# Start-up reorder: layer norm ahead of the table build, x and weight loads spread over three queues, early part of aggT cleared on the scalar engine

A Trainium2 kernel in raw Bass, reviewed for correctness before it was run.

## The reference

~~~python
import numpy as np
import jax
import jax.numpy as jnp
def _softmax(x, axis=-1):
    return jax.nn.softmax(x, axis=axis)
def _gelu(x):
    return jax.nn.gelu(x, approximate=True)
def _silu(x):
    return jax.nn.silu(x)
def _sigmoid(x):
    return jax.nn.sigmoid(x)
def _layernorm(x, axis=-1, eps=1e-05):
    m = jnp.mean(x, axis=axis, keepdims=True)
    v = jnp.var(x, axis=axis, keepdims=True)
    return (x - m) / jnp.sqrt(v + eps)
def _scatter_add(tgt, idx, src, axis=0):
    return tgt.at[idx].add(src)
def _segment_sum(src, seg, n):
    return jax.ops.segment_sum(src, seg, n)
kernel_name = 'mk_gnn_preln_d1_gnn_r8_ce9d1a'
def setup_inputs(seed: int=0):
    np.random.seed(seed)
    _w = jnp.asarray
    def _rec_inputs():
        import jax
        import jax.numpy as jnp
        _gk = jax.random.key(seed)
        x = -0.0006008 + 1.001 * jax.random.normal(jax.random.fold_in(_gk, 1), (12500, 128), jnp.float32)
        src = jax.random.randint(jax.random.fold_in(_gk, 2), (200000,), 0, 12500, jnp.int32)
        dst = jnp.minimum((12500 * jax.random.uniform(jax.random.fold_in(_gk, 3), (200000,)) ** 2.0).astype(jnp.int32), 99999)
        _o = jnp.argsort(dst, stable=True)
        src = src[_o]
        dst = dst[_o]
        edge_attr_64 = 0.000167468 + 1.0002 * jax.random.normal(jax.random.fold_in(_gk, 11), (200000, 64), jnp.float32)
        return (x, src, dst, edge_attr_64)
    x, src, dst, edge_attr_64 = _rec_inputs()
    def _L0_gnn_setup():
        import jax, jax.numpy as jnp
        import numpy as np
        N_NODES = 2500
        N_EDGES = 80000
        HIDDEN = 128
        EDGE_DIM = 64
        def _gru_cell(m, h, Wih, Whh, bih, bhh):
            gi = m @ Wih.T + bih
            gh = h @ Whh.T + bhh
            i_r, i_z, i_n = jnp.split(gi, 3, axis=-1)
            h_r, h_z, h_n = jnp.split(gh, 3, axis=-1)
            r = jax.nn.sigmoid(i_r + h_r)
            z = jax.nn.sigmoid(i_z + h_z)
            n = jnp.tanh(i_n + r * h_n)
            return (1.0 - z) * n + z * h
        def _dmpnn_layer(x, src, dst, edge_attr, W_msg, Wih, Whh, bih, bhh):
            n_nodes = x.shape[0]
            msg = jnp.concatenate([x[src], edge_attr], axis=-1) @ W_msg.T
            agg = jax.ops.segment_sum(msg, dst, num_segments=n_nodes)
            return _gru_cell(agg, x, Wih, Whh, bih, bhh)
        key = jax.random.key(seed)
        ks = jax.random.split(key, 16)
        s_h = 1.0 / np.sqrt(HIDDEN)
        s_m = 1.0 / np.sqrt(HIDDEN + EDGE_DIM)
        return {'x': jax.random.normal(ks[0], (N_NODES, HIDDEN), jnp.float32), 'edge_index': jax.random.randint(ks[1], (2, N_EDGES), 0, N_NODES, jnp.int64), 'edge_attr': jax.random.normal(ks[2], (N_EDGES, EDGE_DIM), jnp.float32), 'W_msg1': jax.random.normal(ks[3], (HIDDEN, HIDDEN + EDGE_DIM), jnp.float32) * s_m, 'Wih1': jax.random.normal(ks[4], (3 * HIDDEN, HIDDEN), jnp.float32) * s_h, 'Whh1': jax.random.normal(ks[5], (3 * HIDDEN, HIDDEN), jnp.float32) * s_h, 'bih1': jnp.zeros((3 * HIDDEN,), jnp.float32), 'bhh1': jnp.zeros((3 * HIDDEN,), jnp.float32), 'W_msg2': jax.random.normal(ks[6], (HIDDEN, HIDDEN + EDGE_DIM), jnp.float32) * s_m, 'Wih2': jax.random.normal(ks[7], (3 * HIDDEN, HIDDEN), jnp.float32) * s_h, 'Whh2': jax.random.normal(ks[8], (3 * HIDDEN, HIDDEN), jnp.float32) * s_h, 'bih2': jnp.zeros((3 * HIDDEN,), jnp.float32), 'bhh2': jnp.zeros((3 * HIDDEN,), jnp.float32)}
    _L0_gnn_all = _L0_gnn_setup()
    _L0_gnn_in = {k: v for k, v in _L0_gnn_all.items() if k in ('W_msg1', 'Wih1', 'Whh1', 'bih1', 'bhh1', 'W_msg2', 'Wih2', 'Whh2', 'bih2', 'bhh2')}
    del _L0_gnn_all
    return {'x': x, 'src': src, 'dst': dst, 'edge_attr_64': edge_attr_64, 'L0_gnn_W_msg1': _L0_gnn_in['W_msg1'], 'L0_gnn_Wih1': _L0_gnn_in['Wih1'], 'L0_gnn_Whh1': _L0_gnn_in['Whh1'], 'L0_gnn_bih1': _L0_gnn_in['bih1'], 'L0_gnn_bhh1': _L0_gnn_in['bhh1'], 'L0_gnn_W_msg2': _L0_gnn_in['W_msg2'], 'L0_gnn_Wih2': _L0_gnn_in['Wih2'], 'L0_gnn_Whh2': _L0_gnn_in['Whh2'], 'L0_gnn_bih2': _L0_gnn_in['bih2'], 'L0_gnn_bhh2': _L0_gnn_in['bhh2']}
def reference(x, src, dst, edge_attr_64, L0_gnn_W_msg1, L0_gnn_Wih1, L0_gnn_Whh1, L0_gnn_bih1, L0_gnn_bhh1, L0_gnn_W_msg2, L0_gnn_Wih2, L0_gnn_Whh2, L0_gnn_bih2, L0_gnn_bhh2):
    import jax
    import jax.numpy as jnp
    def _L0_gnn_ref(x, edge_index, edge_attr, W_msg1, Wih1, Whh1, bih1, bhh1, W_msg2, Wih2, Whh2, bih2, bhh2):
        import jax, jax.numpy as jnp
        import numpy as np
        N_NODES = 2500
        N_EDGES = 80000
        HIDDEN = 128
        EDGE_DIM = 64
        def _gru_cell(m, h, Wih, Whh, bih, bhh):
            gi = m @ Wih.T + bih
            gh = h @ Whh.T + bhh
            i_r, i_z, i_n = jnp.split(gi, 3, axis=-1)
            h_r, h_z, h_n = jnp.split(gh, 3, axis=-1)
            r = jax.nn.sigmoid(i_r + h_r)
            z = jax.nn.sigmoid(i_z + h_z)
            n = jnp.tanh(i_n + r * h_n)
            return (1.0 - z) * n + z * h
        def _dmpnn_layer(x, src, dst, edge_attr, W_msg, Wih, Whh, bih, bhh):
            n_nodes = x.shape[0]
            msg = jnp.concatenate([x[src], edge_attr], axis=-1) @ W_msg.T
            agg = jax.ops.segment_sum(msg, dst, num_segments=n_nodes)
            return _gru_cell(agg, x, Wih, Whh, bih, bhh)
        src, dst = (edge_index[0], edge_index[1])
        x = _dmpnn_layer(x, src, dst, edge_attr, W_msg1, Wih1, Whh1, bih1, bhh1)
        x = _dmpnn_layer(x, src, dst, edge_attr, W_msg2, Wih2, Whh2, bih2, bhh2)
        return x
    edge_index = jnp.stack([src, dst])
    h = jnp.maximum(_layernorm(x, axis=-1), 0.0)
    x = x + _L0_gnn_ref(h, edge_index, edge_attr_64, L0_gnn_W_msg1, L0_gnn_Wih1, L0_gnn_Whh1, L0_gnn_bih1, L0_gnn_bhh1, L0_gnn_W_msg2, L0_gnn_Wih2, L0_gnn_Whh2, L0_gnn_bih2, L0_gnn_bhh2)
    return x
_drawn_inputs = setup_inputs
def setup_inputs(seed=0):
    import zlib
    import numpy as np
    out = dict(_drawn_inputs(seed))
    spreads = {'L0_gnn_bih1': (0.0, 0.1),
     'L0_gnn_bhh1': (0.0, 0.352),
     'L0_gnn_bih2': (0.0, 0.426),
     'L0_gnn_bhh2': (0.0, 0.614)}
    factors = {}
    for name, (base, spread) in spreads.items():
        noise = np.random.default_rng([zlib.crc32(name.encode()), seed]).standard_normal(out[name].shape)
        drawn = base * np.exp(spread * noise) if base else spread * noise
        out[name] = jnp.asarray(drawn.astype(out[name].dtype))
    for name, factor in factors.items():
        out[name] = (out[name] * factor).astype(out[name].dtype)
    return out
~~~

## The kernel before

This version passed the check below.

Parts that the change does not touch are left out, as marked.

~~~python
from contextlib import ExitStack
import concourse.bass as bass
from concourse import mybir
F32 = mybir.dt.float32
BF16 = mybir.dt.bfloat16
I32 = mybir.dt.int32
U32 = mybir.dt.uint32
ALU = mybir.AluOpType
ACT = mybir.ActivationFunctionType
AX = mybir.AxisListType
P = 128
TILES = 4
RING = 6
IDX_RING = 2
WIN = 80
XWIN = 128
XSHIFT = 7
XAT = 256
QUART = 125
NQ = 2
CHUNK = NQ * QUART
LN_C = 2
LN_T = LN_C * NQ
X_LOADS = (1, 2, 2, 5, 5, 5, 5)
EPS = 1e-5
MAGIC = 12582912.0
ITERS = 13
SUBS = 4
SLOTS = SUBS * RING
ROT = 2
W = 5
BT = RING * TILES
VC = BT * W
PACK = 6
PACKS = BT // PACK
SLICES = 8
OFF = 1000.0
AHEAD = 2 * RING
def build(nc, x, src, dst, edge_attr, weights, h_table, x1_table, out):
    N, H = x.shape
    E, D = edge_attr.shape
    GROUP = P * TILES
    FULL = E // GROUP
    REST = (E - FULL * GROUP) // TILES
    GROUPS = FULL + 1
    CHUNKS = N // CHUNK
    NT = N // QUART
    LN_STEPS = CHUNKS // LN_C
    DENSE = ITERS * RING
    STEPS = ITERS * SUBS
    assert FULL == DENSE + STEPS * RING and 0 < REST < P and E == FULL * GROUP + REST * TILES
    assert N == CHUNKS * CHUNK and H == P and sum(X_LOADS) == LN_STEPS and CHUNKS < 64
    ORDERED = (GROUPS, GROUPS - DENSE)
    x_starts = [sum(X_LOADS[:i]) for i in range(len(X_LOADS))]
    COLS = N + XWIN
    SROWS = 98
    SCOLS = 4
    NSTAT = SROWS * SCOLS
    assert NSTAT >= GROUPS and NSTAT - GROUPS < SROWS
    NTILE = ITERS * BT
    TROWS = 104
    TCOLS = NTILE // TROWS
# ... lines 63 to 65 left out
    HS = max(b - a for a, b in zip(slice_at, slice_at[1:]))
    PARTS = ((0, 112), (112, QUART))
    ctx = ExitStack()
    with ctx:
        def sb(name, shape, dt=F32):
            return ctx.enter_context(nc.sbuf_tensor(name, shape, dt))
        def sem(name):
            return ctx.enter_context(nc.semaphore(name))
# ... lines 74 to 145 left out
        NE = TCOLS * P
# ... lines 147 to 172 left out
        CLEAR_EARLY = room[0]
# ... lines 174 to 180 left out
        def bank(name):
            return ctx.enter_context(nc.psum_tensor(name, [P, 512], F32))
# ... lines 183 to 212 left out
        tiles_turned = sem("tiles_turned")
        tables_ready = sem("tables_ready")
        w_turned = sem("w_turned")
        w_kept = sem("w_kept")
        b_turned = sem("b_turned")
        bias_ready = sem("bias_ready")
        ln_stats = sem("ln_stats")
        ln_aggr = sem("ln_aggr")
        ln_std = sem("ln_std")
        ln_rstd = sem("ln_rstd")
        ln_shift = sem("ln_shift")
        ln_relu = sem("ln_relu")
        h_stored = sem("h_stored")
        agg_zeroed = sem("agg_zeroed")
        sums_zeroed = sem("sums_zeroed")
        rel_ready = sem("rel_ready")
        onehot_ready = sem("onehot_ready")
        group_summed = sem("group_summed")
        window_added = sem("window_added")
        rel_x_ready = sem("rel_x_ready")
        x_onehot_ready = sem("x_onehot_ready")
        x_summed = sem("x_summed")
        x_added = sem("x_added")
        pack_hot = sem("pack_hot")
        pack_built = sem("pack_built")
        pack_kept = sem("pack_kept")
        slice_done = sem("slice_done")
# ... lines 240 to 289 left out
        TAIL = (GROUPS - 1, GROUPS - 1 - DENSE)
# ... lines 291 to 299 left out
        def block_of(layer, it):
            return it + layer * ITERS
        def over_groups(eng, n_done, group):
            def one(g, parts, sent):
                n = eng.value_load(extra_i[0:1, bass.ds(g, 1)], min_val=0, max_val=N)
# ... lines 305 to 311 left out
            one(FULL, REST, True)
        def over_blocks(eng, block):
            with eng.Fori(0, ITERS) as it:
                n = eng.value_load(npass_i[0:1, bass.ds(it, 1)], min_val=0, max_val=N)
                with eng.If(n > 0):
                    block(it, n)
        def overflow(eng, body):
            any_over = eng.value_load(over_i[0:1, 0:1], min_val=0, max_val=1)
            with eng.If(any_over > 0):
                body()
        def ready_chunks(eng, step, chunk):
            low = eng.value_load(ready_i[0:1, bass.ds(step, 1)], min_val=0, max_val=CHUNKS)
            high = eng.value_load(ready_i[0:1, bass.ds(step + 1, 1)], min_val=0, max_val=CHUNKS)
            with eng.If(low < high):
                with eng.Fori(low, high) as i:
                    chunk(i)
        def last_chunks(eng, chunk):
            low = eng.value_load(ready_i[0:1, STEPS:STEPS + 1], min_val=0, max_val=CHUNKS)
            with eng.If(low < CHUNKS):
# ... lines 331 to 338 left out
        def edges(a, g, parts):
            w = a.shape[1] if len(a.shape) == 2 else 1
            flat = a if w == 1 else a.rearrange("e d -> (e d)")
            if parts == P:
# ... lines 343 to 345 left out
        def nodes(a, c):
            v = a.rearrange("(c p q) f -> c p (q f)", p=QUART, q=NQ)
            return v[bass.ds(c, 1), :, :].rearrange("o p k -> p (o k)")
        def by_node(a):
            return a.rearrange("(c p q) f -> p c (q f)", p=QUART, q=NQ)
        def hr_chunks(first, last):
            return hr[:, first * NQ:last * NQ, :].rearrange("p (c q) f -> p c (q f)", q=NQ)
        def cols(t, c):
            return t[:, bass.ds(c * CHUNK, CHUNK)]
        def halves(a):
            return a.rearrange("p (n q) -> p q n", q=NQ)
        def row_pairs(a):
            return a.rearrange("p q f -> p (q f)")
        def packed_cols(sl):
            return (slice_at[sl + 1] - slice_at[sl]) * W
        ctx.enter_context(nc.allow_non_contiguous_dma("edge groups are 16 bytes to a partition"))
        block = ctx.enter_context(nc.Block())
        @block.sync
        def _(sp):
            head = (SCOLS - 1) * SROWS * GROUP
            sp.dma_start(dst_rows[:, 0:SCOLS - 1, :],
                         dst[0:head].rearrange("(k p j) -> p k j", p=SROWS, j=GROUP)).then_inc(dst_rows_loaded, 16)
            more = FULL - (SCOLS - 1) * SROWS
            sp.dma_start(dst_rows[0:more, SCOLS - 1, :],
                         dst[head:FULL * GROUP].rearrange("(p j) -> p j", j=GROUP)).then_inc(dst_rows_loaded, 16)
            for p in range(more, SROWS):
                sp.dma_start(dst_rows[p:p + 1, SCOLS - 1, :],
                             dst[E - GROUP:E].rearrange("(o j) -> o j", o=1)).then_inc(dst_rows_loaded, 16)
            for a, to in ((dst, t_dst), (src, t_src)):
                sp.dma_start(to, a[0:NTILE * P].rearrange("(k p e) -> p k e", p=TROWS, e=P)).then_inc(tiles_loaded, 16)
            for k in (0, 1, 2, 4, 6):
                first, last = x_starts[k] * LN_C, (x_starts[k] + X_LOADS[k]) * LN_C
                for a, b in PARTS:
                    sp.dma_start(hr_chunks(first, last)[a:b], by_node(x)[a:b, first:last, :]).then_inc(x_loaded[k], 16)
            def load_edges(layer, it, q, gi, ai):
                r = q % RING
                g = it * RING + ai if gi is None else gathered(it, gi)
                if layer == 0:
                    sp.dma_start(attr[:, r, :, :].rearrange("p j d -> p (j d)"),
                                 edges(edge_attr, g, P)).then_inc(attr_loaded[r], 16)
                sp.dma_start(dst_in[:, r, :], edges(dst, g, P)).then_inc(dst_loaded[r], 16)
            def load_idx(it, gi):
                i, r = gi // RING % IDX_RING, gi % RING
                g = gathered(it, gi)
                if not isinstance(g, int):
                    g = nc.s_assert_within(g, 0, FULL - 1,
# ... lines 392 to 411 left out
            for layer in range(2):
# ... lines 413 to 419 left out
                if layer == 0:
                    for i in range(LN_STEPS):
                        sp.wait_ge(ln_relu, i + 1)
                        for a, b in PARTS:
                            sp.dma_start(by_node(h_table)[a:b, i * LN_C:(i + 1) * LN_C, :],
                                         hr_chunks(i * LN_C, (i + 1) * LN_C)[a:b]).then_inc(h_stored, 16)
                else:
                    sp.wait_ge(out_stored, 16 * CHUNKS)
                    for k in range(SUBS):
                        first, last = (CHUNKS * k + 2) // SUBS, (CHUNKS * (k + 1) + 2) // SUBS
                        for a, b in PARTS:
                            sp.dma_start(hr_chunks(first, last)[a:b],
                                         by_node(x1_table)[a:b, first:last, :]).then_inc(hr_loaded[k], 16)
                with sp.Fori(0, ITERS) as it:
                    with sp.If(it > 0):
# ... lines 435 to 443 left out
                                    load_idx(it + 1, k)
                for r in range(2):
                    slot_free(layer, TAIL[layer] + r)
                    if r == 0:
                        if layer == 0:
                            sp.dma_start(attr[0:REST, r, :, :].rearrange("p j d -> p (j d)"),
                                         edges(edge_attr, FULL, REST)).then_inc(attr_loaded[r], 16)
                        sp.dma_start(idx[0:REST, 0, r, :], edges(src, FULL, REST)).then_inc(idx_loaded[0][r], 16)
                    sp.dma_start(dst_in[0:REST, r, :], edges(dst, FULL, REST)).then_inc(dst_loaded[r], 16)
                overflow(sp, lambda: over_body(layer))
        @block.gpsimd
        def _(pool):
            nc.gpsimd.memset(ident[:, :], 0.0).then_inc(ident_zeroed, 1)
            small = {"allow_small_or_imprecise_dtypes": True}
            nc.gpsimd.iota(lane[:, :], pattern=[[1, XWIN]], base=0, channel_multiplier=0, **small)
            nc.gpsimd.iota(gidx[:, 0:DENSE], pattern=[[SUBS, ITERS], [0, RING]], base=SUBS, channel_multiplier=0, **small)
            nc.gpsimd.iota(gidx[:, DENSE:FULL], pattern=[[1, STEPS], [0, RING]], base=1, channel_multiplier=0, **small)
            nc.gpsimd.memset(gidx[:, FULL:NSTAT], float(STEPS + 1))
            nc.gpsimd.iota(cend[:, :], pattern=[[1, 1]], base=(ROT + 1) * CHUNK, channel_multiplier=CHUNK, **small)
            nc.gpsimd.iota(bend[:, :], pattern=[[1, STEPS]], base=1, channel_multiplier=0, **small)
            nc.gpsimd.memset(late[:, :], float(STEPS + 1)).then_inc(late_made, 1)
            nc.gpsimd.memset(zero[:, :], 0.0)
            nc.gpsimd.memset(eps[:, :], EPS)
            nc.gpsimd.memset(ones[:, :], 1.0)
            nc.gpsimd.iota(row_col[:, :], pattern=[[-W, BT]], base=0, channel_multiplier=1, **small)
            nc.gpsimd.iota(own_row[:, :], pattern=[[1, 1]], base=0, channel_multiplier=1, **small)
            nc.gpsimd.memset(row_of[:, :], 1.0).then_inc(v_rows_made, 1)
            pool.wait_ge(v_rows_made, 1)
            nc.gpsimd.affine_select(out=row_of[:, :], in_=row_of[:, :], compare_op=ALU.is_ge, fill=0.0, base=0,
                                    pattern=[[-W, BT]], channel_multiplier=1).then_inc(v_rows_made, 1)
            pool.wait_ge(v_rows_made, 2)
            nc.gpsimd.affine_select(out=row_of[:, :], in_=row_of[:, :], compare_op=ALU.is_ge, fill=0.0, base=W - 1,
                                    pattern=[[W, BT]], channel_multiplier=-1)
            pool.wait_ge(late_made, 1)
            nc.gpsimd.affine_select(out=late[:, :], in_=late[:, :], compare_op=ALU.is_ge, fill=0.0,
                                    base=-(CHUNKS - ROT - 1), pattern=[[0, 1]], channel_multiplier=1)
            pool.wait_ge(ident_zeroed, 1)
            nc.gpsimd.affine_select(out=ident[:, :], in_=ident[:, :], compare_op=ALU.not_equal, fill=1.0, base=0,
                                    pattern=[[-1, P]], channel_multiplier=1).then_inc(consts_made, 1)
            nc.gpsimd.memset(edgeT[0:D, :], 0.0)
            pool.wait_ge(tables_ready, 1)
            pool.wait_ge(b_turned, 1)
            nc.gpsimd.memset(aggT[:, 0:CLEAR_EARLY], 0.0).then_inc(agg_zeroed, 1)
            over_count = pool.alloc_register("pool_over_count")
            pool.reg_mov(over_count, 0)
            for layer in range(2):
                table = (h_table, x1_table)[layer]
                if layer == 0:
                    pool.wait_ge(h_stored, 16 * len(PARTS) * LN_STEPS)
                else:
                    pool.wait_ge(out_stored, 16 * CHUNKS)
                def gather(s, i, parts):
                    for j in range(TILES):
                        nc.gpsimd.indirect_dma_start(
                            out=rows[0:parts, s, j, :], out_offset=None, in_=table[:, :],
                            in_offset=bass.IndirectOffsetOnAxis(ap=idx[0:parts, i, s, j:j + 1].bitcast(U32), axis=0),
                        ).then_inc(rows_loaded[s], 16)
                def rows_free(gi):
                    if gi >= RING:
                        return place_in(layer, gi - RING)
                    return place_in(layer, gi - RING + SLOTS) - len(order(layer))
                with pool.Fori(0, ITERS) as it:
                    for gi in range(SLOTS):
                        i, r = gi // RING % IDX_RING, gi % RING
                        pool.wait_ge(group_summed, place(layer, it, rows_free(gi)) + (layer * ORDERED[0] + 1 + AHEAD))
                        pool.wait_ge(idx_loaded[i][r], (idx_use(layer, it, gi) + 1) * 16)
                        pool.sem_inc(gather_issued, 1)
                        gather(r, i, P)
                pool.wait_ge(group_summed, layer * ORDERED[0] + place(layer, ITERS, rows_free(0)) + 1 + AHEAD)
                pool.wait_ge(idx_loaded[0][0], (idx_use(layer, ITERS, 0) + 1) * 16)
                pool.sem_inc(gather_issued, 1)
                gather(0, 0, REST)
                def over_gather(g, parts, sent, n, done):
                    pool.wait_ge(over_idx, done * 16 + 16)
                    pool.sem_inc(gather_issued, 1)
                    for j in range(TILES):
# ... lines 520 to 525 left out
        def _(pe):
# ... lines 527 to 547 left out
            nc.tensor.matmul(ps_q[0:1, 0:STEPS], ones[0:CHUNKS, :], bend[0:CHUNKS, :],
                             start=True, stop=True).then_inc(ready_ps_ready, 1)
            pe.wait_ge(w_loaded, 16 * 12)
            pe.wait_ge(tables_ready, 1)
            nc.tensor.transpose(ps_a[:, 0:12], b_raw[:, :], ident[0:12, 0:12]).then_inc(b_turned, 1)
            for layer in range(2):
                for k in range(8):
# ... lines 555 to 557 left out
                    part = D if k == 1 else P
                    nc.tensor.transpose(ps_win[i % 2][0:part, 0:P], w_raw[:, layer, k, 0:part], ident[:, :]).then_inc(w_turned, 1)
            pe.wait_ge(w_kept, 16)
            pe.wait_ge(bias_ready, 1)
            pe.wait_ge(ln_relu, LN_STEPS)
            extra_count = pe.alloc_register("pe_extra_count")
            pe.reg_mov(extra_count, 0)
# ... lines 565 to 579 left out
            for layer in range(2):
# ... lines 581 to 623 left out
                def slice_multiply(blk, sl):
                    if layer == 1 and sl % 2 == 0:
                        pe.wait_ge(hr_loaded[sl // 2], 16 * len(PARTS))
                    if sl == 0:
                        pe.wait_ge(acc_free, blk + 1)
# ... lines 629 to 689 left out
                with pe.Fori(0, ITERS) as it:
                    blk = block_of(layer, it)
                    for q, gi, ai in order(layer):
# ... lines 693 to 705 left out
                        if last:
                            window_of_block(blk)
                        if last or (gi is not None and gi % RING == RING - 1 and gi + 1 < SLOTS):
                            u = SUBS - 1 if last else gi // RING
                            ready_chunks(pe, it * SUBS + u,
                                         lambda i: chunk(i, place(layer, it, q + 1) + layer * ORDERED[0], blk + last,
                                                         blk * (SLICES * PACKS) + (u + 1) * (SLICES * PACKS // SUBS)))
                group(TAIL[layer], 0, 0, REST, ITERS * (SUBS + 1), gather_use(layer, ITERS, 0))
                overflow(pe, over_body)
                last_chunks(pe, lambda i: chunk(i, ORDERED[0] + layer * ORDERED[1], (layer + 1) * ITERS,
                                                (layer + 1) * (ITERS * SLICES * PACKS)))
                turn_back((layer + 1) * CHUNKS)
        @block.vector
        def _(dve):
            step = [0]
            def chained(ins):
                step[0] += 1
                ins.then_inc(prep, 1)
                dve.wait_ge(prep, step[0])
            dve.sem_inc(acc_free, 1)
            dve.sem_inc(window_added, 1)
            dve.sem_inc(over_done, 1)
            dve.wait_ge(dst_rows_loaded, 16 * (2 + SROWS - (FULL - (SCOLS - 1) * SROWS)))
            nc.vector.tensor_reduce(stat[:, 0, :], dst_rows[:, :, :], AX.X, ALU.min)
            chained(nc.vector.tensor_reduce(stat[:, 1, :], dst_rows[:, :, :], AX.X, ALU.max))
            chained(nc.vector.tensor_scalar(stat[:, :, :], stat[:, :, :], 0.0, float(N), ALU.max, ALU.min))
            nc.vector.tensor_copy(stat_b[:, :, :, :],
                                  stat[:, :, :].unsqueeze(3).to_broadcast([SROWS, 2, SCOLS, P])).then_inc(stat_ready, 1)
            dve.wait_ge(tiles_loaded, 32)
            nc.vector.tensor_copy(t_sum, t_src)
            nc.vector.tensor_scalar(t_pair, t_src, 1.0 / CHUNK, -(CHUNK - 1) / (2.0 * CHUNK), ALU.mult, ALU.add)
            chained(nc.vector.tensor_scalar(t_drel, t_dst, float(N), None, ALU.min))
            nc.vector.tensor_scalar(t_pair, t_pair, MAGIC, None, ALU.add)
            nc.vector.tensor_reduce(tb[:, :], t_drel, AX.X, ALU.min)
            chained(nc.vector.tensor_reduce(tm[:, :], t_drel, AX.X, ALU.max))
            nc.vector.tensor_scalar(t_pair, t_pair, MAGIC, None, ALU.subtract)
            chained(nc.vector.tensor_scalar(tb[:, :], tb[:, :], 0.0, None, ALU.max))
            nc.vector.scalar_tensor_tensor(out=t_left, in0=t_pair, scalar=-float(CHUNK), in1=t_sum, op0=ALU.mult, op1=ALU.add)
            nc.vector.tensor_tensor(t_drel, t_drel, tb[:, :].unsqueeze(2).to_broadcast([TROWS, TCOLS, P]), ALU.subtract)
            chained(nc.vector.tensor_tensor(tm[:, :], tm[:, :], tb[:, :], ALU.subtract))
            nc.vector.tensor_scalar(t_lo, t_left, 0.5, -0.25, ALU.mult, ALU.add)
            chained(nc.vector.tensor_scalar(tm[:, :], tm[:, :], 1.0 / W, -(W - 1) / (2.0 * W), ALU.mult, ALU.add))
            nc.vector.tensor_scalar(t_lo, t_lo, MAGIC, None, ALU.add)
            chained(nc.vector.tensor_scalar(tm[:, :], tm[:, :], 0.0, MAGIC, ALU.max, ALU.add))
# ... lines 750 to 754 left out
            nc.vector.tensor_copy(tm_b, tm[:, :].unsqueeze(2).to_broadcast([TROWS, TCOLS, VC]))
            nc.vector.tensor_scalar(t_hi, t_hi, float(W), None, ALU.mult).then_inc(tiles_ready, 1)
            dve.wait_ge(base_ps_ready, 1)
            nc.vector.tensor_copy(base_all[:, :], ps_win[0][:, 0:NSTAT])
# ... lines 759 to 790 left out
            nc.vector.scalar_tensor_tensor(out=v_pass[:, :], in0=v_pass[:, :], scalar=1.0, in1=v_bad[:, :],
                                           op0=ALU.add, op1=ALU.mult)
            nc.vector.scalar_tensor_tensor(out=vrel[:, :], in0=v_bad[:, :], scalar=OFF, in1=vrel[:, :],
                                           op0=ALU.mult, op1=ALU.add)
            chained(nc.vector.tensor_reduce(over[:, 1:2], v_bad[:, :], AX.X, ALU.max))
            nc.vector.tensor_copy(npass_i, v_pass[0:1, :])
            chained(nc.vector.tensor_tensor(over[:, 0:1], over[:, 0:1], over[:, 1:2], ALU.max))
            nc.vector.tensor_copy(over_i, over[0:1, 0:1])
            chained(nc.vector.tensor_scalar(over_need[:, :], over[:, 0:1], float(STEPS + 1), None, ALU.mult))
            chained(nc.vector.tensor_tensor(need[0:VC, :], need[0:VC, :], over_need[:, :], ALU.max))
            nc.vector.tensor_scalar(bend[0:VC, :], bend[0:VC, :], need[0:VC, 0:1], None, ALU.is_ge).then_inc(need_ready, 1)
            nc.vector.memset(ready_i[0:1, 0:1], 0)
            dve.wait_ge(ready_ps_ready, 1)
            nc.vector.tensor_copy(ready_i[0:1, 1:STEPS + 1], ps_q[0:1, 0:STEPS]).then_inc(tables_ready, 1)
            for c in range(LN_STEPS + 1):
                if c < LN_STEPS:
                    if c in x_starts:
                        dve.wait_ge(x_loaded[x_starts.index(c)], 16 * len(PARTS))
                    for t in range(c * LN_T, (c + 1) * LN_T):
                        ins = nc.vector.bn_stats(bn[:, t, :], hr[:, t, :])
                    ins.then_inc(ln_stats, 1)
                if c >= 1:
                    dve.wait_ge(ln_std, c)
                    last = slice((c - 1) * LN_T, c * LN_T)
                    nc.vector.reciprocal(rstd[:, last], std[:, last]).then_inc(ln_rstd, 1)
                if c < LN_STEPS:
                    dve.wait_ge(ln_stats, c + 1)
                    for t in range(c * LN_T, (c + 1) * LN_T):
                        ins = nc.vector.bn_aggr(mv[:, t, :], bn[:, t, :])
                    ins.then_inc(ln_aggr, 1)
                if c >= 1:
                    dve.wait_ge(ln_rstd, c)
                    nc.vector.scalar_tensor_tensor(out=shift[:, last], in0=mv[:, last, 0], scalar=-1.0, in1=rstd[:, last],
                                                   op0=ALU.mult, op1=ALU.mult).then_inc(ln_shift, 1)
            dve.wait_ge(b_turned, 1)
            chained(nc.vector.tensor_copy(bT[:, :], ps_a[:, 0:12]))
            for layer in range(2):
                o = 6 * layer
                ins = nc.vector.tensor_tensor(b_gate[:, layer, :], bT[:, o:o + 2], bT[:, o + 3:o + 5], ALU.add)
            ins.then_inc(bias_ready, 1)
            dve.wait_ge(w_turned, 16)
            nc.vector.memset(aggT[:, CLEAR_EARLY:COLS], 0.0).then_inc(sums_zeroed, 1)
            dve.wait_ge(sums_zeroed, 1)
            dve.wait_ge(agg_zeroed, 1)
            extra_count = dve.alloc_register("dve_extra_count")
            dve.reg_mov(extra_count, 0)
            over_count = dve.alloc_register("dve_over_count")
            dve.reg_mov(over_count, 0)
            again_count = dve.alloc_register("dve_again_count")
            dve.reg_mov(again_count, 0)
            def block_cols(table, it, first, n):
                return table[:, bass.ds(it * BT + first, n)]
            def find_columns(to, offsets, it):
                dve.drain()
                nc.vector.tensor_scalar(off_a[:, :], offsets, W - 0.5, OFF, ALU.is_ge, ALU.mult)
                nc.vector.tensor_scalar(off_b[:, :], offsets, 0.0, OFF, ALU.is_lt, ALU.mult)
                nc.vector.tensor_tensor(to[:, :], offsets, block_cols(hi_t, it, 0, BT), ALU.add)
                dve.drain()
# ... lines 849 to 867 left out
            for layer in range(2):
                def onehot_of(p, g, s, dst_n):
# ... lines 870 to 873 left out
                    nc.vector.tensor_tensor(
                        onehot[:, s % 2, :, :],
                        lane[:, 0:WIN].unsqueeze(1).to_broadcast([P, TILES, WIN]),
                        rel[:, s % 2, :].unsqueeze(2).to_broadcast([P, TILES, WIN]), ALU.is_equal).then_inc(onehot_ready, 1)
                def onehot_after(it, q):
                    n = len(order(layer))
# ... lines 880 to 886 left out
                def over_group(g, parts, sent, n, done):
# ... lines 888 to 893 left out
                    with dve.Fori(0, n) as k:
# ... lines 895 to 916 left out
                        if ins is None:
                            ins = nc.vector.tensor_copy(off_a[0:1, 0:1], ones[0:1, :])
                        ins.then_inc(x_added, 1)
                        dve.wait_ge(x_added, count)
                        dve.sem_inc(block_seen, 1)
                    dve.sem_inc(over_done, 1)
                def add_window(p, g, s, parts, sent):
# ... lines 924 to 929 left out
                    if sent:
                        a = aggT[:, bass.ds(base, WIN)]
                        ins = nc.vector.tensor_tensor(a, a, ps_win[s % 2][:, 0:WIN], ALU.add)
                    ins.then_inc(window_added, 1)
                def pack_of(blk, sl, k):
                    n = sl * PACKS + k
                    dve.wait_ge(pack_built, blk * (SLICES * PACKS) + (n + 1))
                    v_pack(v_cur, sl, k).then_inc(pack_hot, 1)
                def add_tiles(table, first):
                    for t in range(BT):
                        at = dve.value_load(table[0:1, bass.ds(first + t, 1)], min_val=0, max_val=N)
# ... lines 941 to 975 left out
                def over_body():
                    over_groups(dve, over_count, over_group)
                    over_blocks(dve, over_block)
                    for k in range(2):
                        lo_pack(ITERS, k)
                        ins = v_pack(v_cur, 0, k)
                    ins.then_inc(over_restored, 1)
                def add_nodes(cc):
                    dve.wait_ge(h_turned, cc)
# ... lines 985 to 988 left out
                def chunk(i):
# ... lines 990 to 996 left out
                    nc.vector.scalar_tensor_tensor(out=r_sb[:, :], in0=ps_nh, scalar=bT[:, o + 5:o + 6],
                                                   in1=r_sb[:, :], op0=ALU.add, op1=ALU.mult).then_inc(t_scaled, 1)
                    dve.wait_ge(t_scaled, cc + 1)
                    nc.vector.tensor_tensor(r_sb[:, :], r_sb[:, :], ps_ni, ALU.add).then_inc(t_ready, 1)
# ... lines 1001 to 1003 left out
                    dve.wait_ge(d_ready, cc + 1)
                    nc.vector.tensor_tensor(m_sb[:, :], m_sb[:, :], z_sb[:, :], ALU.mult).then_inc(zd_ready, 1)
                    dve.wait_ge(zd_ready, cc + 1)
                    nc.vector.tensor_tensor(m_sb[:, :], m_sb[:, :], r_sb[:, :], ALU.add).then_inc(h_ready, 1)
# ... lines 1008 to 1016 left out
                with dve.Fori(0, ITERS) as it:
                    blk = block_of(layer, it)
                    for q, gi, ai in order(layer):
# ... lines 1020 to 1022 left out
                        if gi is not None:
# ... lines 1024 to 1036 left out
                            elif sl == SLICES - 1:
                                prepare(it + 1)
                                nc.vector.tensor_scalar(v_onehot[:, :], lane[0:VC, :], vrel[:, bass.ds(it, 1)], None,
                                                        ALU.is_equal).then_inc(v_hot_made, 1)
                        last = q + 1 == len(order(layer))
                        if last:
                            add_block(it, blk)
                        if last or (gi is not None and gi % RING == RING - 1 and gi + 1 < SLOTS):
                            u = SUBS - 1 if last else gi // RING
                            ready_chunks(dve, it * SUBS + u, chunk)
                add_window(TAIL[layer], FULL, 0, REST, True)
                added_before(TAIL[layer] + 1)
                overflow(dve, over_body)
                last_chunks(dve, chunk)
                if layer == 1:
                    add_nodes(2 * CHUNKS)
        @block.scalar
        def _(act):
            act.sem_inc(chunk_done, 1)
            act.sem_inc(pack_kept, 2)
            act.sem_inc(out_ready, 1)
            for k in (3, 5):
                first, last = x_starts[k] * LN_C, (x_starts[k] + X_LOADS[k]) * LN_C
                for a, b in PARTS:
                    act.dma_start(hr_chunks(first, last)[a:b], by_node(x)[a:b, first:last, :]).then_inc(x_loaded[k], 16)
            for layer in range(2):
                w_msg, w_ih, w_hh, b_ih, b_hh = weights[layer]
                act.dma_start(w_raw[:, layer, 0, :], w_msg[:, 0:H]).then_inc(w_loaded, 16)
                act.dma_start(w_raw[:, layer, 1, 0:D], w_msg[:, H:H + D]).then_inc(w_loaded, 16)
                act.dma_start(w_raw[:, layer, 2:5, :], w_ih.rearrange("(t p) k -> p t k", p=P)).then_inc(w_loaded, 16)
                act.dma_start(w_raw[:, layer, 5:8, :], w_hh.rearrange("(t p) k -> p t k", p=P)).then_inc(w_loaded, 16)
                for k, b in enumerate((b_ih, b_hh)):
                    o = 6 * layer + 3 * k
                    act.dma_start(b_raw[o:o + 3, :], b.rearrange("(t p) -> t p", p=P)).then_inc(w_loaded, 16)
            act.wait_ge(consts_made, 1)
            for i in range(LN_STEPS + 2):
                if i < LN_STEPS:
                    act.wait_ge(ln_aggr, i + 1)
                    nc.scalar.activation(std[:, i * LN_T:(i + 1) * LN_T], mv[:, i * LN_T:(i + 1) * LN_T, 1], ACT.Sqrt,
                                         bias=eps[0:QUART, :]).then_inc(ln_std, 1)
                if i >= 2:
                    c = i - 2
                    act.wait_ge(ln_shift, c + 1)
                    for t in range(c * LN_T, (c + 1) * LN_T):
                        ins = nc.scalar.activation(hr[:, t, :], hr[:, t, :], ACT.Relu,
                                                   bias=shift[:, t:t + 1], scale=rstd[:, t:t + 1])
                    ins.then_inc(ln_relu, 1)
            for i in range(16):
                layer, k = i // 8, i % 8
                part = D if k == 1 else P
                act.wait_ge(w_turned, i + 1)
                nc.scalar.copy(wT[0:part, layer, k, :], ps_win[i % 2][0:part, 0:P]).then_inc(w_kept, 1)
            act.wait_ge(bias_ready, 1)
            again_count = act.alloc_register("act_again_count")
            act.reg_mov(again_count, 0)
            def keep_pack(sl, k):
                n = slice_at[sl + 1] - slice_at[sl]
                return nc.scalar.copy(
                    a_blk[:, 0:n, k * PACK * W:(k + 1) * PACK * W].rearrange("p h (j w) -> p j h w", w=W),
                    (ps_q, ps_c)[k % 2][0:QUART, 0:PACK * n * W].rearrange("p (j h w) -> p j h w", j=PACK, w=W))
            for layer in range(2):
                def pack(blk, sl, k):
                    act.wait_ge(pack_built, blk * (SLICES * PACKS) + (sl * PACKS + k + 3))
                    if k == 0:
                        act.wait_ge(slice_done, blk * SLICES + (sl + 1))
                    keep_pack(sl, k).then_inc(pack_kept, 1)
                def keep_acc():
                    return nc.scalar.copy(v_rows[:, :], ps_v[0:VC, 0:H])
                def over_block(it, n):
                    with act.Fori(0, n):
# ... lines 1107 to 1114 left out
                def nodes_out(i):
                    cc = layer * CHUNKS + i
                    if layer == 0:
                        act.wait_ge(h_turned, cc)
                        nc.scalar.copy(row_pairs(out_sb[:, :, :]), ps_t).then_inc(out_ready, 1)
                    act.wait_ge(out_ready, cc + 1)
                    act.dma_start(nodes((x1_table, out)[layer], chunk_at(i - 1)),
# ... lines 1122 to 1127 left out
                def chunk(i):
# ... lines 1129 to 1132 left out
                    if layer == 1:
                        for k in range(SUBS):
                            act.wait_ge(hr_loaded[k], 16 * len(PARTS))
                    nc.scalar.copy(h_rows[:, :, :], hr[:, bass.ds(c * NQ, NQ), :]).then_inc(h_rows_kept, 1)
                    with act.If(i > 0):
                        nodes_out(past_first(i))
                    if layer == 1:
                        act.dma_start(x_in, nodes(x, c)).then_inc(x_in_loaded, 16)
                    act.wait_ge(hch_turned, cc + 1)
                    nc.scalar.copy(h_ch[:, :], ps_h).then_inc(hch_kept, 1)
                    act.wait_ge(msg_ready, cc + 1)
                    nc.scalar.copy(m_sb[:, :], ps_m).then_inc(m_kept, 1)
                    act.wait_ge(r_summed, cc + 1)
                    nc.scalar.activation(r_sb[:, :], ps_r, ACT.Sigmoid,
# ... lines 1147 to 1150 left out
                    if layer == 0:
                        nc.scalar.copy(cols(aggT, c), zero[:, 0:1].to_broadcast([P, CHUNK])).then_inc(agg_cleared, 1)
                    act.wait_ge(t_ready, cc + 1)
                    nc.scalar.activation(r_sb[:, :], r_sb[:, :], ACT.Tanh, bias=bT[:, o + 2:o + 3]).then_inc(n_ready, 1)
# ... lines 1155 to 1172 left out
_WEIGHTS = ["W_msg", "Wih", "Whh", "bih", "bhh"]
def kernel(**inputs):
# ... lines 1175 to 1181 left out
    for name in names:
        a = _np.ascontiguousarray(inputs[name])
        arrays[f"in_{name}_dram"] = a
        aps[name] = nc.dram_tensor(f"in_{name}_dram", a.shape, _mybir.dt.from_np(a.dtype), kind="ExternalInput").ap()
    shape = arrays["in_x_dram"].shape
    h_table = nc.dram_tensor("h_table", shape, F32, kind="Internal").ap()
    x1_table = nc.dram_tensor("x1_table", shape, F32, kind="Internal").ap()
    out = nc.dram_tensor("out_dram", shape, F32, kind="ExternalOutput").ap()
# ... lines 1190 to 1194 left out
~~~

## The change

The start-up of the kernel is rearranged so that layer norm of x begins as soon as the first rows arrive, instead of after the edge tables have been built on the vector engine. The x loads move to the front of the sync, scalar and gpsimd queues through a shared helper `load_x`, and the weight loads move from the scalar queue to the gpsimd queue. Gpsimd no longer waits for the tables before its first gathers. The scalar engine now clears `aggT[:, 0:CLEAR_EARLY]`, and a new semaphore `edge_zeroed` covers the clear of `edgeT`.

~~~diff
--- before.py
+++ after.py
@@ -223,8 +223,9 @@
         ln_shift = sem("ln_shift")
         ln_relu = sem("ln_relu")
         h_stored = sem("h_stored")
         agg_zeroed = sem("agg_zeroed")
+        edge_zeroed = sem("edge_zeroed")
         sums_zeroed = sem("sums_zeroed")
         rel_ready = sem("rel_ready")
         onehot_ready = sem("onehot_ready")
         group_summed = sem("group_summed")
@@ -357,12 +358,18 @@
         def row_pairs(a):
             return a.rearrange("p q f -> p (q f)")
         def packed_cols(sl):
             return (slice_at[sl + 1] - slice_at[sl]) * W
+        def load_x(eng, loads):
+            for k in loads:
+                first, last = x_starts[k] * LN_C, (x_starts[k] + X_LOADS[k]) * LN_C
+                for a, b in PARTS:
+                    eng.dma_start(hr_chunks(first, last)[a:b], by_node(x)[a:b, first:last, :]).then_inc(x_loaded[k], 16)
         ctx.enter_context(nc.allow_non_contiguous_dma("edge groups are 16 bytes to a partition"))
         block = ctx.enter_context(nc.Block())
         @block.sync
         def _(sp):
+            load_x(sp, (0, 1, 2, 4))
             head = (SCOLS - 1) * SROWS * GROUP
             sp.dma_start(dst_rows[:, 0:SCOLS - 1, :],
                          dst[0:head].rearrange("(k p j) -> p k j", p=SROWS, j=GROUP)).then_inc(dst_rows_loaded, 16)
             more = FULL - (SCOLS - 1) * SROWS
@@ -372,12 +379,8 @@
                 sp.dma_start(dst_rows[p:p + 1, SCOLS - 1, :],
                              dst[E - GROUP:E].rearrange("(o j) -> o j", o=1)).then_inc(dst_rows_loaded, 16)
             for a, to in ((dst, t_dst), (src, t_src)):
                 sp.dma_start(to, a[0:NTILE * P].rearrange("(k p e) -> p k e", p=TROWS, e=P)).then_inc(tiles_loaded, 16)
-            for k in (0, 1, 2, 4, 6):
-                first, last = x_starts[k] * LN_C, (x_starts[k] + X_LOADS[k]) * LN_C
-                for a, b in PARTS:
-                    sp.dma_start(hr_chunks(first, last)[a:b], by_node(x)[a:b, first:last, :]).then_inc(x_loaded[k], 16)
             def load_edges(layer, it, q, gi, ai):
                 r = q % RING
                 g = it * RING + ai if gi is None else gathered(it, gi)
                 if layer == 0:
@@ -452,8 +455,9 @@
                     sp.dma_start(dst_in[0:REST, r, :], edges(dst, FULL, REST)).then_inc(dst_loaded[r], 16)
                 overflow(sp, lambda: over_body(layer))
         @block.gpsimd
         def _(pool):
+            load_x(pool, (5, 6))
             nc.gpsimd.memset(ident[:, :], 0.0).then_inc(ident_zeroed, 1)
             small = {"allow_small_or_imprecise_dtypes": True}
             nc.gpsimd.iota(lane[:, :], pattern=[[1, XWIN]], base=0, channel_multiplier=0, **small)
             nc.gpsimd.iota(gidx[:, 0:DENSE], pattern=[[SUBS, ITERS], [0, RING]], base=SUBS, channel_multiplier=0, **small)
@@ -479,12 +483,18 @@
                                     base=-(CHUNKS - ROT - 1), pattern=[[0, 1]], channel_multiplier=1)
             pool.wait_ge(ident_zeroed, 1)
             nc.gpsimd.affine_select(out=ident[:, :], in_=ident[:, :], compare_op=ALU.not_equal, fill=1.0, base=0,
                                     pattern=[[-1, P]], channel_multiplier=1).then_inc(consts_made, 1)
-            nc.gpsimd.memset(edgeT[0:D, :], 0.0)
-            pool.wait_ge(tables_ready, 1)
-            pool.wait_ge(b_turned, 1)
-            nc.gpsimd.memset(aggT[:, 0:CLEAR_EARLY], 0.0).then_inc(agg_zeroed, 1)
+            for layer in range(2):
+                w_msg, w_ih, w_hh, b_ih, b_hh = weights[layer]
+                pool.dma_start(w_raw[:, layer, 0, :], w_msg[:, 0:H]).then_inc(w_loaded, 16)
+                pool.dma_start(w_raw[:, layer, 1, 0:D], w_msg[:, H:H + D]).then_inc(w_loaded, 16)
+                pool.dma_start(w_raw[:, layer, 2:5, :], w_ih.rearrange("(t p) k -> p t k", p=P)).then_inc(w_loaded, 16)
+                pool.dma_start(w_raw[:, layer, 5:8, :], w_hh.rearrange("(t p) k -> p t k", p=P)).then_inc(w_loaded, 16)
+                for k, b in enumerate((b_ih, b_hh)):
+                    o = 6 * layer + 3 * k
+                    pool.dma_start(b_raw[o:o + 3, :], b.rearrange("(t p) -> t p", p=P)).then_inc(w_loaded, 16)
+            nc.gpsimd.memset(edgeT[0:D, :], 0.0).then_inc(edge_zeroed, 1)
             over_count = pool.alloc_register("pool_over_count")
             pool.reg_mov(over_count, 0)
             for layer in range(2):
                 table = (h_table, x1_table)[layer]
@@ -724,8 +734,28 @@
                 dve.wait_ge(prep, step[0])
             dve.sem_inc(acc_free, 1)
             dve.sem_inc(window_added, 1)
             dve.sem_inc(over_done, 1)
+            for c in range(LN_STEPS + 1):
+                if c < LN_STEPS:
+                    if c in x_starts:
+                        dve.wait_ge(x_loaded[x_starts.index(c)], 16 * len(PARTS))
+                    for t in range(c * LN_T, (c + 1) * LN_T):
+                        ins = nc.vector.bn_stats(bn[:, t, :], hr[:, t, :])
+                    ins.then_inc(ln_stats, 1)
+                if c >= 1:
+                    dve.wait_ge(ln_std, c)
+                    last = slice((c - 1) * LN_T, c * LN_T)
+                    nc.vector.reciprocal(rstd[:, last], std[:, last]).then_inc(ln_rstd, 1)
+                if c < LN_STEPS:
+                    dve.wait_ge(ln_stats, c + 1)
+                    for t in range(c * LN_T, (c + 1) * LN_T):
+                        ins = nc.vector.bn_aggr(mv[:, t, :], bn[:, t, :])
+                    ins.then_inc(ln_aggr, 1)
+                if c >= 1:
+                    dve.wait_ge(ln_rstd, c)
+                    nc.vector.scalar_tensor_tensor(out=shift[:, last], in0=mv[:, last, 0], scalar=-1.0, in1=rstd[:, last],
+                                                   op0=ALU.mult, op1=ALU.mult).then_inc(ln_shift, 1)
             dve.wait_ge(dst_rows_loaded, 16 * (2 + SROWS - (FULL - (SCOLS - 1) * SROWS)))
             nc.vector.tensor_reduce(stat[:, 0, :], dst_rows[:, :, :], AX.X, ALU.min)
             chained(nc.vector.tensor_reduce(stat[:, 1, :], dst_rows[:, :, :], AX.X, ALU.max))
             chained(nc.vector.tensor_scalar(stat[:, :, :], stat[:, :, :], 0.0, float(N), ALU.max, ALU.min))
@@ -801,28 +831,8 @@
             nc.vector.tensor_scalar(bend[0:VC, :], bend[0:VC, :], need[0:VC, 0:1], None, ALU.is_ge).then_inc(need_ready, 1)
             nc.vector.memset(ready_i[0:1, 0:1], 0)
             dve.wait_ge(ready_ps_ready, 1)
             nc.vector.tensor_copy(ready_i[0:1, 1:STEPS + 1], ps_q[0:1, 0:STEPS]).then_inc(tables_ready, 1)
-            for c in range(LN_STEPS + 1):
-                if c < LN_STEPS:
-                    if c in x_starts:
-                        dve.wait_ge(x_loaded[x_starts.index(c)], 16 * len(PARTS))
-                    for t in range(c * LN_T, (c + 1) * LN_T):
-                        ins = nc.vector.bn_stats(bn[:, t, :], hr[:, t, :])
-                    ins.then_inc(ln_stats, 1)
-                if c >= 1:
-                    dve.wait_ge(ln_std, c)
-                    last = slice((c - 1) * LN_T, c * LN_T)
-                    nc.vector.reciprocal(rstd[:, last], std[:, last]).then_inc(ln_rstd, 1)
-                if c < LN_STEPS:
-                    dve.wait_ge(ln_stats, c + 1)
-                    for t in range(c * LN_T, (c + 1) * LN_T):
-                        ins = nc.vector.bn_aggr(mv[:, t, :], bn[:, t, :])
-                    ins.then_inc(ln_aggr, 1)
-                if c >= 1:
-                    dve.wait_ge(ln_rstd, c)
-                    nc.vector.scalar_tensor_tensor(out=shift[:, last], in0=mv[:, last, 0], scalar=-1.0, in1=rstd[:, last],
-                                                   op0=ALU.mult, op1=ALU.mult).then_inc(ln_shift, 1)
             dve.wait_ge(b_turned, 1)
             chained(nc.vector.tensor_copy(bT[:, :], ps_a[:, 0:12]))
             for layer in range(2):
                 o = 6 * layer
@@ -831,8 +841,9 @@
             dve.wait_ge(w_turned, 16)
             nc.vector.memset(aggT[:, CLEAR_EARLY:COLS], 0.0).then_inc(sums_zeroed, 1)
             dve.wait_ge(sums_zeroed, 1)
             dve.wait_ge(agg_zeroed, 1)
+            dve.wait_ge(edge_zeroed, 1)
             extra_count = dve.alloc_register("dve_extra_count")
             dve.reg_mov(extra_count, 0)
             over_count = dve.alloc_register("dve_over_count")
             dve.reg_mov(over_count, 0)
@@ -1054,21 +1065,9 @@
         def _(act):
             act.sem_inc(chunk_done, 1)
             act.sem_inc(pack_kept, 2)
             act.sem_inc(out_ready, 1)
-            for k in (3, 5):
-                first, last = x_starts[k] * LN_C, (x_starts[k] + X_LOADS[k]) * LN_C
-                for a, b in PARTS:
-                    act.dma_start(hr_chunks(first, last)[a:b], by_node(x)[a:b, first:last, :]).then_inc(x_loaded[k], 16)
-            for layer in range(2):
-                w_msg, w_ih, w_hh, b_ih, b_hh = weights[layer]
-                act.dma_start(w_raw[:, layer, 0, :], w_msg[:, 0:H]).then_inc(w_loaded, 16)
-                act.dma_start(w_raw[:, layer, 1, 0:D], w_msg[:, H:H + D]).then_inc(w_loaded, 16)
-                act.dma_start(w_raw[:, layer, 2:5, :], w_ih.rearrange("(t p) k -> p t k", p=P)).then_inc(w_loaded, 16)
-                act.dma_start(w_raw[:, layer, 5:8, :], w_hh.rearrange("(t p) k -> p t k", p=P)).then_inc(w_loaded, 16)
-                for k, b in enumerate((b_ih, b_hh)):
-                    o = 6 * layer + 3 * k
-                    act.dma_start(b_raw[o:o + 3, :], b.rearrange("(t p) -> t p", p=P)).then_inc(w_loaded, 16)
+            load_x(act, (3,))
             act.wait_ge(consts_made, 1)
             for i in range(LN_STEPS + 2):
                 if i < LN_STEPS:
                     act.wait_ge(ln_aggr, i + 1)
@@ -1085,9 +1084,11 @@
                 layer, k = i // 8, i % 8
                 part = D if k == 1 else P
                 act.wait_ge(w_turned, i + 1)
                 nc.scalar.copy(wT[0:part, layer, k, :], ps_win[i % 2][0:part, 0:P]).then_inc(w_kept, 1)
+            act.wait_ge(tables_ready, 1)
             act.wait_ge(bias_ready, 1)
+            nc.scalar.copy(aggT[:, 0:CLEAR_EARLY], zero[:, 0:1].to_broadcast([P, CLEAR_EARLY])).then_inc(agg_zeroed, 1)
             again_count = act.alloc_register("act_again_count")
             act.reg_mov(again_count, 0)
             def keep_pack(sl, k):
                 n = slice_at[sl + 1] - slice_at[sl]
~~~

## The check

The check is the build for the chip, then a run in the instruction-level simulator with its race detector on. The run must end, and the outputs must be finite and agree with the reference within bounds. The ways it can end:

A. it passes
B. a data race: two accesses to the same memory (SBUF, PSUM or DRAM) that nothing orders, a PSUM bank conflict among them
C. a semaphore race: a wait that different increments can meet, or an increment or clear that is not ordered with a wait and can change what the wait sees
D. deadlock or hang: instructions wait on each other for ever, whether the build finds the cycle, the simulator stops, or the run times out
E. NaN or inf turns up in an output or on the way
F. wrong values: finite, but they differ from the reference by more than the check allows
G. a read of memory that was never written or still holds another tile's data, or an access out of bounds
H. the build refuses the kernel: no space, an operand or instruction that the hardware rules do not allow, or a check of the builder such as low-precision accumulation
I. the chip stops the program with an error

## The review, before the run

**Clear of aggT[:, 0:CLEAR_EARLY].** This region lends its bytes to start-up scratch. The old gpsimd clear waited for `tables_ready` and `b_turned`. The scalar copy waits for `tables_ready` and `bias_ready`. DVE raises `bias_ready` only after `dve.wait_ge(b_turned, 1)`, so both old conditions still hold. The source `zero` is set on gpsimd before `consts_made`, which the scalar engine awaits before its layer-norm loop. DVE's own memset covers `CLEAR_EARLY:COLS`, which is disjoint. DVE still waits for `agg_zeroed` before any window add.

**edgeT.** The memset used to be covered by a later gpsimd increment of `agg_zeroed`. It now carries `edge_zeroed`, and DVE waits for that before its first add. There is one increment and one wait of 1.

**Layer-norm scratch (`bn`, `mv`, `std`, `rstd`, `shift`).** The allocations are not shown. They cannot lie in the early part of `aggT`, since the old gpsimd clear ran beside layer norm and would have raced. If they lie in the late part, the DVE memset waits for `w_turned` 16. That is expected to follow scalar `w_kept` copies through the two-bank reuse of `ps_win`, and those copies follow the last Relu. This chain is unchanged. Sharing bytes with table scratch would matter now that the order is reversed, but no visible line suggests it.

**Order that was lost.** Formerly `ln_relu` implied that the tables were done, because DVE built them first. Gpsimd also waited for `tables_ready` itself. Now SP can enter its main loop and gpsimd can fill `rows` while DVE still reads `dst_rows` and the `t_*` views. This is harmless unless `rows`, `attr`, `idx` or `dst_in` share bytes with that scratch. `aggT` has 12628 columns. `dst_rows` takes 2048, each `t_*` view 384 and `w_raw` 2048, so the scratch fits there without borrowing `rows`. This deserves the least trust.

The runtime flags `over_i` and `extra_i` are read by SP and gpsimd at the layer end. Waits on late `group_summed` values precede those reads, and PE produces those values after its own `tables_ready` wait.

**Counts.**
- `w_loaded`: 2 layers × (4 + 2) DMAs = 12, and PE waits for `16 * 12`.
- `x_loaded[k]`: two DMAs from one queue each, with a wait of 32. Loads 0, 1, 2, 4 go on sync, 3 on scalar, and 5, 6 on gpsimd. All seven appear exactly once.
- The `prep` counter used by `chained` is not touched by the layer-norm loop, so its numbering holds.
- The `ln_*` counts are the same loop, moved whole.

**Deadlock.** DVE layer norm needs x and `ln_std`. Scalar needs `consts_made`, which gpsimd reaches with waits only on itself. PE needs `w_loaded`, issued by gpsimd with no wait on DVE. Scalar weight copies need `w_turned`, which needs `tables_ready`; DVE raises that after layer norm without needing the copies. `bias_ready` comes before DVE's wait for `w_turned`. Scalar then clears `aggT`, and DVE proceeds. Gpsimd waits next for `h_stored`, which needs only layer norm and SP. No cycle appears.

**DMA rules.** The moved loads are plain copies between HBM and SBUF, fp32 on the path for x as before. Gpsimd may issue them. The largest, 112 × 10 runs of 1 KiB, is about 1120 descriptors, modest for the Pool ring. `hr` was already loaded at start with no waits, so earlier issue adds no hazard. `w_raw` and `b_raw` are only written later than before.

**In-place Relu.** Scalar rewrites `hr` chunk i-2 in its trip i, while DVE reads later chunks. The orders through `ln_stats`, `ln_aggr` and `ln_shift` are unchanged.

**Other.** The scalar copy is SBUF only, so no PSUM bank gains a new user. The broadcast form `zero[:, 0:1].to_broadcast` is already used per chunk. One more semaphore is added. The arithmetic is identical.

A 82%, B 8%, C 2%, D 2%, E 1%, F 1%, G 2%, H 1%, I 1%.

Forecast: A

## The result

The version passed the check. It also gave the right result on a Trainium2 chip.

## Which parts matter

Each of these was run through the same check:

- the change without its part at lines 483 to 728 (from `nc.gpsimd.memset(edgeT[0:D, :], 0.0)`) of the kernel before: deadlocked ("DeadlockException: Deadlock detected! / simulate(): machine quiescent with 22 timeline(s) still parked — deadlock: /   core 0 I-11188: parked on SemWait { wait: SyncWait { sync_type: semaphore, id: 161, ant_name: Some("ln_aggr"), wait_mode: sem_ge_imm, wait_value: Some(1), wait_reg: None }, receive_overhead_ns: 8 }")
- the change without its part at lines 805 to 835 (from `for c in range(LN_STEPS + 1):`) of the kernel before: produced NaN or inf ("NonfiniteError: rows has 245 nonfinite elements, 49%")
- the change without its part at lines 1058 to 1090 (from `for k in (3, 5):`) of the kernel before: failed with a data race ("RaceCondition: Single-core race (core 0) / WRITE(hr) without proper synchronization with prior op WRITE(hr) that updates x_loaded5 to 16, but this WRITE only waited on x_loaded5 >= 0. Both are SDMA packets (numbered per (queue, engine) ring, over the whole run, in the order their producers registered them): prior is packets on SWDGE queue 0 (qPoolDynamic) engines 0,1,2,3,4,5,6,7,8,9,10,11,12,13,14,15 (#0 on engine 0); current is packets on HWDGE queue of Activation (qActDynamicHW) engines 0,1,2,3,4,5,6,7,8,9,10,11,12,13,14,15 (#2 on engine 0): different ")

## Why

The change moves work between queues. What had to survive was that each load and increment still exists exactly once, that each wait can be met, and that accesses to shared scratch bytes stay ordered.

**Layer norm appears once.** In the new order the loop stands right after `dve.sem_inc(over_done, 1)`, and the copy after `tables_ready` is gone.
- With the part holding the early copy left out, the old copy was also gone. The scalar engine's wait `act.wait_ge(ln_aggr, i + 1)` stands at the head of its layer-norm loop, and its trip i = 0 asks for 1. The only raiser, `ins.then_inc(ln_aggr, 1)` on DVE, was in neither place. The scalar engine therefore waited for ever on DVE, as the tool says for `ln_aggr` at value 1. That run also lacked the gpsimd weight loads, so PE's `pe.wait_ge(w_loaded, 16 * 12)` could not have been met either.
- With the removal left out, the loop ran twice and the run gave nonfinite `rows`. In the second pass, waits such as `dve.wait_ge(ln_std, c)` are already met by the first pass. The second `bn_stats` can then read `hr` that the in-place Relu has rewritten, while `std` is not recomputed. The message's 245 at 49% fits an access of 500 elements, the size of one step's slice of `std`, `rstd` or `shift` (125 partitions by 4), and it names `rows`. That hints that layer-norm scratch lies in the bytes of `rows`, where the gathers write, but the step that makes the nonfinite numbers is not shown. That run also dropped the DVE wait on `edge_zeroed`, so it does not isolate the loop.

**Each x load has one issuer.** Sync takes loads 0, 1, 2, 4, scalar takes 3 and gpsimd takes 5, 6. Each issues two DMAs, so `x_loaded[k]` reaches 32, which is the wait `16 * len(PARTS)`. With the scalar part left out, scalar still issued load 5 beside gpsimd's copy. The tool reported two unordered writes of `hr`, one from the Pool queue and one from the Activation queue. That the bytes are equal does not help, because nothing orders the writes and the semaphore could pass 32 on a mixture of both. That run also issued the weight loads from both queues and lacked scalar's clear of `aggT`.

**Weights.** Two layers of four matrix loads and two bias loads make 12 DMAs, which matches PE's wait. Gpsimd reaches them after waiting only on `v_rows_made`, `late_made` and `ident_zeroed`, all raised by itself. PE's wait on `w_loaded` therefore does not depend on anything PE does. A `tables_ready` wait left ahead of them on gpsimd would still find a raiser, since the DVE lines shown need no weights to reach it, though it would delay them (not run).

**Clear of `aggT[:, 0:CLEAR_EARLY]`.** The scalar copy follows `act.wait_ge(tables_ready, 1)` and `act.wait_ge(bias_ready, 1)`. DVE raises `bias_ready` after its own wait on `b_turned`, so both conditions of the old clear hold. The source `zero` is set on gpsimd ahead of `consts_made`, which scalar awaits first. DVE still waits for `agg_zeroed` before its layer loop. Clearing before `tables_ready` is raised could overwrite scratch that the table build still uses (not run).

**`edgeT`.** Its memset used to be covered by a later gpsimd increment of `agg_zeroed`. With that increment moved to scalar, the memset needs its own, and `edge_zeroed` gives it: one increment, one wait of 1. No run isolates it.

**Sharing of scratch.** Gpsimd now reaches its gathers without its own wait on `tables_ready`, and layer norm precedes the table build. The allocations are left out above. The pass with the race detector on shows no unordered overlap in that run. It does not show whether the bytes are disjoint or merely ordered by other waits.

## On a chip

The version also gave the right result on a Trainium2 chip, so a right result was seen on hardware; nothing shown says how many runs were made. A simulator pass alone would leave open how the moved Pool work behaves in time. The Trainium skill's GPSIMD Engine Reference says that consecutive Pool instructions are not a barrier between the Q7 cores, and here the `edgeT` memset carries its own increment.

## The review in hindsight

The forecast of A was right. The deciding steps were the counts: "All seven appear exactly once" for the x loads, 12 DMAs against `16 * 12` for the weights, and "the same loop, moved whole" for layer norm. The runs with a part left out fail where those counts break: a doubled load 5 races, a missing loop deadlocks on `ln_aggr`, and a doubled loop ends in nonfinite values.

The transfer of the old clear's conditions to `tables_ready` and `bias_ready` was traced to the line that raises `bias_ready`, which is stronger than noting that some wait exists.

The place named as least trusted, the bytes shared between table scratch and the buffers that SP and gpsimd fill earlier, was argued by column sizes. That is a likelihood, and it was left as one, with 8% on B. The result agrees with it, but the lines shown could not close it.

## What to carry to other kernels

When loads or loops are moved between engine queues, list every item with its one issuer and match the total to each wait. In the runs here a load issued from two queues was a data race on the destination, and a loop removed from both places left another engine parked for ever on the first wait for its semaphore. When a clear moves to another engine, carry each of its old waits across by name or by a traced chain, and give its own semaphore to any neighbouring write that the old increment also covered.
